# A change to a kernel

A Trainium2 kernel in raw Bass. Each change is traced through the code before it is run; then its result is given, and at the end why.

## The inputs

From the reference program:

~~~python
kernel_name = 'mk_conv_preact_d2_conv_nhwc256_313a43'
~~~

The reference program's inputs, by name, type and shape:

~~~text
x: float32 [4, 128, 128, 256]
L0_conv_ln_g: float32 [256]
L0_conv_ln_b: float32 [256]
L0_conv_in_proj_w: float32 [1024, 256]
L0_conv_conv_w: float32 [512, 4]
L0_conv_conv_b: float32 [512]
L0_conv_x_proj_w: float32 [48, 512]
L0_conv_dt_proj_w: float32 [512, 16]
L0_conv_dt_proj_b: float32 [512]
L0_conv_A_log: float32 [512, 16]
L0_conv_D: float32 [512]
L0_conv_out_proj_w: float32 [256, 512]
L0_conv_proj_w: float32 [256, 256]
L0_conv_proj_b: float32 [256]
L0_conv_skip_scale: float32 [1]
L1_conv_wg: float32 [3, 3, 256]
L1_conv_wg1: float32 [3, 3, 256]
L1_conv_g_gamma: float32 [256]
L1_conv_g_beta: float32 [256]
L1_conv_g_mean: float32 [256]
L1_conv_g_var: float32 [256]
L1_conv_g1_gamma: float32 [256]
L1_conv_g1_beta: float32 [256]
L1_conv_g1_mean: float32 [256]
L1_conv_g1_var: float32 [256]
L1_conv_out_gamma: float32 [256]
L1_conv_out_beta: float32 [256]
L1_conv_out_mean: float32 [256]
L1_conv_out_var: float32 [256]
~~~

## The kernel

This version passes the check below. Parts that the changes do not touch are left out, as marked.

~~~python
import numpy as np
import concourse.bass as bass
from concourse import mybir
from contextlib import ExitStack
F32 = mybir.dt.float32
BF16 = mybir.dt.bfloat16
U8 = mybir.dt.uint8
ALU = mybir.AluOpType
ACT = mybir.ActivationFunctionType
P = 128
T = 512
LEAD = 2
GN_EPS0, LN_EPS = 1e-5, 1e-5
GROUPS = 32
SERIES_BELOW = 2.0 ** -6
class Signal:
    def __init__(self, sem, per):
        self.sem, self.per = sem, per
    def of(self, t, k):
        return t * self.per + (LEAD * self.per + k)
def token_mixer(nc, a, debug=False):
    x = a["x"]
    B, H, W, C = x.shape
    L = H * W
    NCH = L // T
    Q = T // P
    KC = C // P
    DI = a["in_proj_wT"].shape[1] // 2
    KD = DI // P
    N = a["A_log"].shape[1]
    R = a["dt_proj_wT"].shape[0]
    DT0 = 3 * 2 * N
    TAPS = a["conv_w"].shape[1]
    HALO = TAPS - 1
# ... lines 35 to 38 left out
    with ctx:
        def sb(name, shape, dt=F32):
            return ctx.enter_context(nc.sbuf_tensor(name, shape, dt))
        def signal(name, per):
            s = Signal(ctx.enter_context(nc.semaphore(name)), per)
            signals.append(s)
            return s
        def sem(name):
            return ctx.enter_context(nc.semaphore(name))
# ... lines 48 to 55 left out
        in_w = sb("in_w", [P, KC, 2 * DI])
# ... lines 57 to 97 left out
        with (
# ... lines 99 to 104 left out
            nc.psum_tensor("stat_psum", [P, 2, 512], F32) as stat_psum,
# ... lines 106 to 114 left out
        ):
# ... lines 116 to 128 left out
            def _(dve):
                nc.vector.memset(zeros[:], 0.0)
                nc.vector.memset(minus_half[:], -0.5).then_inc(const_ready, 1)
                for b in range(B):
# ... lines 133 to 148 left out
                    nc.vector.tensor_tensor(stat_diff[:], stat_mv[:, 0, :], stat_mean[:], ALU.subtract).then_inc(stat_step, 1)
                    dve.wait_ge(stat_step, done + 3)
                    nc.vector.tensor_tensor(stat_diff[:], stat_diff[:], stat_diff[:], ALU.mult).then_inc(stat_step, 1)
                    dve.wait_ge(stat_step, done + 4)
                    nc.vector.tensor_tensor(stat_diff[:], stat_diff[:], stat_mv[:, 1, :], ALU.add).then_inc(stat_step, 1)
# ... lines 154 to 156 left out
                    nc.vector.tensor_scalar(stat_rstd[:], stat_psum[:, 1, 0:GROUPS], GN_EPS0, None, ALU.add).then_inc(stat_step, 1)
                    dve.wait_ge(stat_pow, b + 1)
                    nc.vector.tensor_copy(gn_scale[:, b, :], stat_rstd[:])
                    nc.vector.scalar_tensor_tensor(gn_shift[:, b, :], stat_mean[:], -1.0, stat_rstd[:],
                                                   ALU.mult, ALU.mult).then_inc(stat_step, 1)
# ... lines 162 to 178 left out
            def _(act):
                act.wait_ge(loaded, 16 * len(loads))
                nc.scalar.activation(decay[:], a_log[:], ACT.Exp).then_inc(act_ready, 1)
# ... lines 182 to 190 left out
def mixer_layer(nc, a, ctx, env):
    (B, L, NCH, Q, KC, C, DI, KD, N, R, DT0, TAPS, HALO, x_tok, x1_dram) = (
        env[k] for k in "B L NCH Q KC C DI KD N R DT0 TAPS HALO x_tok x1_dram".split())
    (ident, select, in_w, xp_w, dt_w, out_w, proj_w, conv_w, conv_b, dt_b, skip_D, decay, ln_g, ln_b,
     proj_b, skip_ident, zeros, minus_half, gn_scale, gn_shift, x1_mv) = (
        env[k] for k in ("ident select in_w xp_w dt_w out_w proj_w conv_w conv_b dt_b skip_D decay ln_g ln_b "
                         "proj_b skip_ident zeros minus_half gn_scale gn_shift x1_mv").split())
    def sb(name, shape, dt=F32):
        return ctx.enter_context(nc.sbuf_tensor(name, shape, dt))
    signals = []
    def signal(name, per):
        s = Signal(ctx.enter_context(nc.semaphore(name)), per)
        signals.append(s)
        return s
    xt = sb("xt", [P, Q, C])
    gy = sb("gy", [P, Q, C])
    gn_now = sb("gn_now", [P, 2, 32])
    eps = sb("eps", [P, Q])
    held = sb("held", [P, 2])
    bn1 = sb("bn1", [P, Q, 6])
    mv1 = sb("mv1", [P, Q, 2])
# ... lines 212 to 218 stand in the diff
    large = sb("large", [P, KD, T], U8)
    delta = sb("delta", [P, 2, KD, T])
    du = sb("du", [P, 2, KD, T])
    dtT = sb("dtT", [P, T])
    bc_high = sb("bc_high", [DT0, T], BF16)
    bc_mid = bc_high
    bc_rest = dtT[0:DT0, :]
    bc3 = sb("bc3", [DT0, 2, T], BF16)
    dA = sb("dA", [P, 2, KD, T + 1])
    hh = sb("hh", [P, 2, KD, T + 1])
    hc = sb("hc", [P, 2, KD, T])
    carry = sb("carry", [P, N, KD])
    xr = sb("xr", [P, Q, C])
    z2 = sb("z2", [P, Q, C])
    bn2 = sb("bn2", [P, Q, 6])
    mv2 = sb("mv2", [P, Q, 2])
    rstd2 = sb("rstd2", [P, Q])
    z2T = sb("z2T", [P, KC, T])
    x1 = sb("x1", [P, KC, T])
    x1_bn = sb("x1_bn", [P, 2 * NCH, 6])
    x1_batch = sb("x1_batch", [P, 2])
    y_ps = ctx.enter_context(nc.psum_tensor("y_ps", [P, KD, T], F32))
    B_ps = ctx.enter_context(nc.psum_tensor("B_ps", [P, T], F32))
    C_ps = ctx.enter_context(nc.psum_tensor("C_ps", [P, T], F32))
    G = ctx.enter_context(nc.psum_tensor("G", [P, 2, T], F32))
# ... lines 244 to 247 left out
    ln1_mv = signal("ln1_mv", 1)
    ln1_eps = signal("ln1_eps", 1)
    ln1_rstd = signal("ln1_rstd", 1)
# ... lines 251 to 259 stand in the diff
    dt_evac = signal("dt_evac", 1)
    bc_split = signal("bc_split", 1)
    bc_step = signal("bc_step", 3)
# ... lines 263 to 274 stand in the diff
    carry_zeroed = signal("carry_zeroed", 1)
    B_ready = signal("B_ready", N)
    C_ready = signal("C_ready", N)
    dBu_done = signal("dBu_done", N)
    scan_done = signal("scan_done", N)
# ... lines 280 to 287 stand in the diff
    ln2_rstd = signal("ln2_rstd", 1)
    ln2_norm = signal("ln2_norm", 1)
    z2_T = signal("z2_T", 1)
# ... lines 291 to 293 left out
    x1_evac = signal("x1_evac", 2)
    x1_stored = signal("x1_stored", 16)
    x1_stats = signal("x1_stats", 1)
# ... lines 297 to 302 stand in the diff
            t0 = b * NCH
            front(b, 0, t0, 0, alone=True)
            period(b, 0, t0, 0, has_back=False, has_front=True)
            with eng.Fori(0, NCH // 2 - 1) as i:
                period(b, i * 2 + 1, t0 + i * 2 + 1, 1, has_back=True, has_front=True)
                period(b, i * 2 + 2, t0 + i * 2 + 2, 0, has_back=True, has_front=True)
            period(b, NCH - 1, t0 + NCH - 1, 1, has_back=True, has_front=False)
            back(b, NCH - 1, t0 + NCH - 1, 1)
    def wait(eng, sig, t, k):
        eng.wait_ge(sig.sem, sig.of(t, k))
    @block.sync
    def _(sp):
        for s in signals:
            sp.sem_inc(s.sem, LEAD * s.per)
        def front(b, j, t, par, alone=False):
            wait(sp, gn_scaled, t - 1, 1)
            sp.dma_start(xt[:], x_tok[b, bass.ds(j * T, T), :].rearrange("(q p) c -> p q c", p=P)
# ... lines 320 to 335 left out
        def back(b, j, t, par):
            load_residual(b, j, t)
            store(b, j, t)
# ... lines 339 to 341 left out
    def _(pool):
# ... lines 343 to 345 left out
        def rstd(t, mv, out, got_mv, eps_added, done):
            wait(pool, got_mv, t, 1)
            nc.gpsimd.tensor_tensor(out[:], mv[:, :, 1], eps[:], ALU.add).then_inc(eps_added.sem, 1)
            wait(pool, eps_added, t, 1)
            nc.gpsimd.tensor_tensor(out[:], out[:], minus_half[:, 0:Q], ALU.pow).then_inc(done.sem, 1)
        def groups(tile):
            return tile[:].rearrange("p q (g c) -> p q g c", g=GROUPS)
        def per_group(tile):
            return tile.unsqueeze(3).broadcast_to([P, Q, GROUPS, C // GROUPS])
        def front_norm(b, t):
            wait(pool, x_loaded, t, 16)
            wait(pool, xn_T, t - 1, 1)
            nc.gpsimd.tensor_tensor(groups(gy), groups(xt), per_group(gn_now[:, 0:1]),
                                    ALU.mult).then_inc(gn_scaled.sem, 1)
# ... lines 360 to 394 stand in the diff
        act.wait_ge(zeroed, 1)
# ... lines 396 to 402 stand in the diff
                wait(act, scan_done, t - 1, N - 1 + n)
            for m in range(KD):
                last = nc.scalar.activation(dA[:, buf, m, 1:T + 1], delta[:, par, m], ACT.Exp,
                                            scale=decay[:, m, n:n + 1])
            last.then_inc(dA_ready.sem, 1)
            if n >= 2:
                wait(act, hC_done, t, n - 1)
                wait(act, carry_saved, t, n - 1)
            else:
                wait(act, hC_done, t - 1, N - 1 + n)
                wait(act, carry_saved, t - 1, N - 1 + n)
            nc.scalar.copy(hh[:, buf, :, 0], carry[:, n, :]).then_inc(carry_loaded.sem, 1)
            if n:
                save_carry(t, n - 1)
        def save_carry(t, n):
            wait(act, scan_done, t, n + 1)
            wait(act, carry_loaded, t, n + 1)
            nc.scalar.copy(carry[:, n, :], hh[:, n % 2, :, T]).then_inc(carry_saved.sem, 1)
        def front_xn(t, par):
            wait(act, xn_T, t, 1)
            for k in range(KC):
                nc.scalar.activation(xnT[:, par, k], G[:, k], ACT.Identity, bias=ln_b[:, k:k + 1],
# ... lines 425 to 449 stand in the diff
            nc.scalar.copy(dtT[DT0:DT0 + R, :], G[DT0:DT0 + R, 0]).then_inc(dt_evac.sem, 1)
            nc.scalar.copy(bc3[0:2 * N, par], G[0:2 * N, 0])
            nc.scalar.copy(bc_high[:], G[0:DT0, 0]).then_inc(bc_split.sem, 1)
        def front_dt(t, par, m0, m1):
            for m in range(m0, m1):
                wait(act, dtp_mm, t, m + 1)
# ... lines 456 to 468 stand in the diff
                nc.scalar.activation(z2T[:, k], G[:, k], ACT.Identity, bias=ln_b[:, k:k + 1],
                                     scale=ln_g[:, k:k + 1]).then_inc(z2_evac.sem, 1)
        def back_x1(t):
            wait(act, x1_stored, t - 1, 16)
            wait(act, x1_stats, t - 1, 1)
            for k in range(KC):
                wait(act, x1_mm, t, k + 1)
                nc.scalar.activation(x1[:, k], G[:, k], ACT.Identity, bias=proj_b[:, k:k + 1]
                                     ).then_inc(x1_evac.sem, 1)
        def front(b, j, t, par, alone=False):
            wait(act, carry_saved, t - 1, N)
            nc.scalar.copy(carry[:].rearrange("p n k -> p (n k)"), zeros[:]).then_inc(carry_zeroed.sem, 1)
# ... lines 481 to 524 stand in the diff
                wait(dve, hC_done, t, n - 1)
            else:
                wait(dve, carry_saved, t - 1, N - 1 + n)
# ... lines 528 to 539 stand in the diff
                wait(dve, y_acc, t, n - 1)
            else:
                wait(dve, y_acc, t - 1, N - 1 + n)
            nc.vector.tensor_tensor(hc[:, buf], hh[:, buf, :, 1:T + 1],
                                    C_ps[:].unsqueeze(1).broadcast_to([P, KD, T]), ALU.mult).then_inc(hC_done.sem, 1)
        def hold():
            nc.vector.memset(held[:, 0:1], 0.0)
        def moments(t, src, bn, mv, stats, got_mv):
            for q in range(Q):
                last = nc.vector.bn_stats(bn[:, q, :], src(q))
            last.then_inc(stats.sem, 1)
            wait(dve, stats, t, 1)
            hold()
            for q in range(Q):
                last = nc.vector.bn_aggr(mv[:, q, :], bn[:, q, :])
            last.then_inc(got_mv.sem, 1)
        def front_moments(t):
            wait(dve, gn_done, t, 1)
            moments(t, lambda q: gy[:, q, :], bn1, mv1, ln1_stats, ln1_mv)
        def front_norm(t):
            wait(dve, ln1_rstd, t, 1)
            for q in range(Q):
# ... lines 562 to 576 stand in the diff
            wait(dve, bc_split, t, 1)
            nc.vector.tensor_tensor(bc_rest, G[0:DT0, 0], bc_high[:], ALU.subtract).then_inc(bc_step.sem, 1)
            wait(dve, bc_step, t, 1)
            nc.vector.tensor_copy(bc_mid[:], bc_rest).then_inc(bc_step.sem, 1)
            nc.vector.tensor_copy(bc3[2 * N:4 * N, par], dtT[2 * N:4 * N, :])
# ... lines 582 to 609 stand in the diff
            for k in range(KC):
                last = nc.vector.bn_stats(x1_bn[:, bass.ds(j * 2 + k, 1), :], x1[:, k])
            last.then_inc(x1_stats.sem, 1)
# ... lines 613 to 644 stand in the diff
            wait(dve, x1_stats, t, 1)
            hold()
            nc.vector.bn_aggr(x1_batch[:], x1_bn[:].rearrange("p n s -> p (n s)")).then_inc(x1_total, 1)
            dve.wait_ge(x1_total, b * 2 + 1)
            nc.vector.tensor_copy(x1_mv[:, :, bass.ds(b, 1)], x1_batch[:].unsqueeze(2)).then_inc(x1_total, 1)
            dve.wait_ge(x1_total, b * 2 + 2)
        batch(dve, front, period, back)
    @block.tensor
    def _(pe):
        def spread_B(t, par, n):
            if n == 0:
                wait(pe, bc_step, t, 3)
            wait(pe, dBu_done, t, n)
            nc.tensor.matmul(B_ps[:], select[:, n, :], bc3[:, par], start=True, stop=True).then_inc(B_ready.sem, 1)
# ... lines 659 to 661 left out
        def add_y(t, n):
            if n == 0:
                wait(pe, y_evac, t - 1, KD)
            wait(pe, hC_done, t, n + 1)
# ... lines 666 to 702 stand in the diff
                if m >= 2:
# ... lines 704 to 717 stand in the diff
                    last = nc.tensor.matmul(o, xs[:, par, m, q * P:(q + 1) * P], out_w[:, m, :],
                                            start=(m == 0), stop=(m == KD - 1))
                    for k in range(KC if m == 0 else 0):
                        nc.tensor.matmul(G[:, q // 2, (q % 2) * C + k * P:(q % 2) * C + (k + 1) * P],
# ... lines 722 to 731 stand in the diff
            last.then_inc(z2_T.sem, 1)
        def back_proj(t, k0, k1):
            if k0 == 0:
                wait(pe, z2_evac, t, 2)
                wait(pe, xr_loaded, t, 16)
            for k in range(k0, k1):
                for c in range(KC):
                    last = nc.tensor.matmul(G[:, k], proj_w[:, c, bass.ds(k, P, KC)], z2T[:, c],
                                            start=(c == 0), stop=(c == KC - 1))
                    for q in range(Q if c == 0 else 0):
                        nc.tensor.matmul(G[:, k, q * P:(q + 1) * P], xr[:, q, bass.ds(k, P, KC)], ident[:],
                                         start=False, stop=False, skip_group_check=True)
# ... lines 744 to 782 stand in the diff
K_STEPS, DT, BN_EPS, GN_EPS1 = 5, 0.2, 1e-3, 1e-5
ROWS = 4
def diffusion_layer(nc, a, ctx, ident, minus_half, x1_mv, B, H, W, C):
    KC = C // P
    NR = H // ROWS
    M = ROWS * W
    assert W == P and M == T and KC == 2 and NR % 2 == 0 and NR >= 6
# ... lines 790 to 792 left out
    def sb(name, shape, dt=F32):
        return ctx.enter_context(nc.sbuf_tensor(name, shape, dt))
    signals = []
    def signal(name, per):
        s = Signal(ctx.enter_context(nc.semaphore(name)), per)
        signals.append(s)
        return s
    def wait(eng, sig, t, k):
        eng.wait_ge(sig.sem, sig.of(t, k))
# ... lines 802 to 814 left out
    with (
        nc.psum_tensor("g2_psum", [P, 2, 512], F32) as g2_psum,
# ... lines 817 to 821 left out
    ):
# ... lines 823 to 827 left out
        def _(dve):
# ... lines 829 to 833 left out
            nc.vector.tensor_scalar(bn_s[:], bn_in[:, :, 3, :], BN_EPS, None, ALU.add).then_inc(c_step, 1)
            dve.wait_ge(c_pow, 1)
            nc.vector.tensor_tensor(bn_s[:], bn_s[:], bn_in[:, :, 0, :], ALU.mult).then_inc(c_step, 1)
            dve.wait_ge(c_step, 2)
            nc.vector.tensor_tensor(bn_b[:], bn_in[:, :, 2, :], bn_s[:], ALU.mult).then_inc(c_step, 1)
            dve.wait_ge(c_step, 3)
            nc.vector.tensor_tensor(bn_b[:], bn_in[:, :, 1, :], bn_b[:], ALU.subtract).then_inc(c_step, 1)
# ... lines 841 to 846 left out
            nc.vector.tensor_tensor(g2_var[:], x1_mv[:, 0, :], g2_mean[:], ALU.subtract).then_inc(c_step, 1)
            dve.wait_ge(c_step, 6)
            nc.vector.tensor_tensor(g2_var[:], g2_var[:], g2_var[:], ALU.mult).then_inc(c_step, 1)
            dve.wait_ge(c_step, 7)
            nc.vector.tensor_tensor(g2_var[:], g2_var[:], x1_mv[:, 1, :], ALU.add).then_inc(c_step, 1)
            dve.wait_ge(c_mean, 2)
            nc.vector.tensor_scalar(g2_scale[:], g2_psum[:, 1, 0:B], GN_EPS1, None, ALU.add).then_inc(c_step, 1)
# ... lines 854 to 862 left out
        def _(pool):
            half = minus_half[:, 0:3 * KC].rearrange("p (a k) -> p a k", k=KC)
            pool.wait_ge(c_step, 1)
            nc.gpsimd.tensor_tensor(bn_s[:], bn_s[:], half, ALU.pow).then_inc(c_pow, 1)
# ... lines 867 to 960 left out
        def prep(b, r, u, par, top=False, bottom=False):
# ... lines 962 to 980 left out
        def period(b, r, u, par, finishes, prepares, bottom=False):
# ... lines 982 to 988 left out
    def _(act):
        def norm(b, u, par):
            scale, bias = g2_now[:, 0:1], g2_now[:, 1:2]
# ... lines 992 to 1004 left out
        def squares(u):
            wait(act, sob, u, 4)
            nc.scalar.activation(flat(gy[:]), flat(gy[:]), ACT.Square, scale=0.5)
            nc.scalar.activation(flat(gx[:]), flat(gx[:]), ACT.Square, scale=0.5).then_inc(squared.sem, 1)
        def fluxes(u, conv):
# ... lines 1010 to 1015 left out
            for k in range(KC):
                scale, bias = bn_s[:, conv, k:k + 1], bn_b[:, conv, k:k + 1]
# ... lines 1018 to 1026 left out
        def finish_relu(u):
            wait(act, h_done, u, K_STEPS)
            wait(act, fo_T, u - 1, 1)
            for k in range(KC):
                last = nc.scalar.activation(fo[:, k], hb[:, (K_STEPS - 1) % 3, k, :, 1:W + 1], ACT.Relu,
                                            bias=bn_b[:, 2, k:k + 1], scale=bn_s[:, 2, k:k + 1])
# ... lines 1033 to 1039 left out
        def prep(b, r, u, par, top=False, bottom=False):
            nc.scalar.copy(g2_now[:, 0:1], g2_scale[:, bass.ds(b, 1)])
            nc.scalar.copy(g2_now[:, 1:2], g2_shift[:, bass.ds(b, 1)]).then_inc(batch_norm, 1)
# ... lines 1043 to 1050 left out
        def period(b, r, u, par, finishes, prepares, bottom=False):
# ... lines 1052 to 1063 left out
    def _(pool):
        tt = nc.gpsimd.tensor_tensor
        def sums(u):
# ... lines 1067 to 1070 left out
            tt(sum_w[:].rearrange(rows), left, right, ALU.add).then_inc(sums_done.sem, 1)
            tt(dif_w[:].rearrange(rows), right, left, ALU.subtract).then_inc(sums_done.sem, 1)
        def old_factor(u, par):
            wait(pool, coef, u, 9)
            tt(flat(c_old[:, par]), flat(dd[:]), flat(dbx[:]), ALU.subtract).then_inc(old_done.sem, 1)
            wait(pool, old_done, u, 1)
            tt(flat(c_old[:, par]), flat(c_old[:, par]), flat(dby[:]), ALU.subtract).then_inc(old_done.sem, 1)
        def channel_factors(u, par):
# ... lines 1079 to 1082 left out
            tt(flat(dv[:]), flat(dd[:]), flat(ay[:]), ALU.mult).then_inc(dv_done.sem, 1)
# ... lines 1084 to 1087 left out
            tt(c_same[:, par, 1], dby[:, 1], dv[:, 1], ALU.subtract).then_inc(dv_done.sem, 1)
        def sources(u, par):
# ... lines 1090 to 1093 left out
            tt(src2[:], c_old[:, par], fsrc, ALU.mult).then_inc(src_steps.sem, 1)
            wait(pool, e2_done, u, 4)
            wait(pool, acc_done, u - 1, 1)
            tt(src1[:], c_own[:, par], fsrc, ALU.mult).then_inc(src_steps.sem, 1)
            wait(pool, src_steps, u, 2)
            tt(flat(src2[:]), flat(src2[:]), flat(src[:, par]), ALU.add).then_inc(src_steps.sem, 1)
            wait(pool, src_steps, u, 3)
            tt(flat(src1[:]), flat(src1[:]), flat(src2[:]), ALU.add).then_inc(src_steps.sem, 1)
        def old_term(u, par, it):
# ... lines 1103 to 1108 left out
            tt(q_old[:], c_old[:, par], state(par, it - 1)[:, :, :, 1:W + 1], ALU.mult).then_inc(q_old_done.sem, 1)
            wait(pool, q_old_done, u, 2 * (it - 2) + 1)
            tt(flat(q_old[:]), flat(q_old[:]), flat(src[:, par]), ALU.add).then_inc(q_old_done.sem, 1)
        def add_residual(u):
            wait(pool, fo_done, u, 1)
            wait(pool, xres_loaded, u, 16)
            tt(flat(fo[:]), flat(fo[:]), flat(xres[:]), ALU.add).then_inc(added.sem, 1)
        def prep(b, r, u, par, top=False, bottom=False):
# ... lines 1117 to 1122 left out
        def period(b, r, u, par, finishes, prepares, bottom=False):
# ... lines 1124 to 1138 left out
    def _(dve):
        tt, stt, ts = nc.vector.tensor_tensor, nc.vector.scalar_tensor_tensor, nc.vector.tensor_scalar
        def step(u, par, it):
# ... lines 1142 to 1151 left out
            tt(q_left[:], c_left[:, par], h[:, :, :, 0:W], ALU.mult).then_inc(q_left_done.sem, 1)
            tt(q_right[:], c_right[:, par], h[:, :, :, 2:W + 2], ALU.mult).then_inc(q_right_done.sem, 1)
            if it:
                tt(q_own[:], c_own[:, par], h[:, :, :, 1:W + 1], ALU.mult).then_inc(q_own_done.sem, 1)
# ... lines 1156 to 1159 left out
            tt(flat(q_moved[:]), flat(c_moved[:, par]), flat(moved_ps[:]), ALU.mult).then_inc(q_moved_done.sem, 1)
            wait(dve, q_moved_done, u, 2 * it + 1)
            wait(dve, q_same_done, u, it + 1)
            tt(flat(q_moved[:]), flat(q_moved[:]), flat(q_same[:]), ALU.add).then_inc(q_moved_done.sem, 1)
# ... lines 1164 to 1172 left out
            tt(new[:, :, :, 1:W + 1], acc_ps[:], q_moved[:], ALU.add).then_inc(h_done.sem, 1)
# ... lines 1174 to 1179 left out
        def sobel(u):
# ... lines 1181 to 1184 left out
            stt(sum_w[:].rearrange(rows), sn[:, :, :, 1:W + 1].rearrange(rows), 2.0, sum_w[:].rearrange(rows),
                ALU.mult, ALU.add).then_inc(sob.sem, 1)
            tt(flat(gx[:]), flat(dif_w[:, :, 0:ROWS]), flat(dif_w[:, :, 2:ROWS + 2]), ALU.add).then_inc(sob.sem, 1)
            wait(dve, sob, u, 1)
            tt(flat(gy[:]), flat(sum_w[:, :, 2:ROWS + 2]), flat(sum_w[:, :, 0:ROWS]), ALU.subtract).then_inc(sob.sem, 1)
            wait(dve, sob, u, 2)
            stt(flat(gx[:]), flat(dif_w[:, :, 1:ROWS + 1]), 2.0, flat(gx[:]), ALU.mult, ALU.add).then_inc(sob.sem, 1)
        def diffusivities(u):
            wait(dve, squared, u, 1)
            ts(gy[:], gy[:], 1.0, None, ALU.add).then_inc(coef.sem, 1)
            ts(gx[:], gx[:], 1.0, None, ALU.add).then_inc(coef.sem, 1)
            wait(dve, coef, u, 2)
            tt(flat(pq[:]), flat(gy[:]), flat(gx[:]), ALU.mult).then_inc(coef.sem, 1)
            tt(flat(den[:]), flat(gy[:]), flat(gx[:]), ALU.add).then_inc(coef.sem, 1)
            wait(dve, coef, u, 4)
            stt(flat(den[:]), flat(den[:]), 2 * DT, flat(pq[:]), ALU.mult, ALU.add).then_inc(coef.sem, 1)
# ... lines 1201 to 1205 left out
            tt(flat(dd[:]), flat(pq[:]), flat(den[:]), ALU.mult).then_inc(coef.sem, 1)
            stt(flat(dbx[:]), flat(gx[:]), 2 * DT, flat(den[:]), ALU.mult, ALU.mult).then_inc(coef.sem, 1)
            stt(flat(dby[:]), flat(gy[:]), 2 * DT, flat(den[:]), ALU.mult, ALU.mult).then_inc(coef.sem, 1)
# ... lines 1209 to 1232 left out
        def prep(b, r, u, par, top=False, bottom=False):
# ... lines 1234 to 1239 left out
        def period(b, r, u, par, finishes, prepares, bottom=False):
# ... lines 1241 to 1313 left out
        def prep(b, r, u, par, top=False, bottom=False):
# ... lines 1315 to 1320 left out
        def period(b, r, u, par, finishes, prepares, bottom=False):
# ... lines 1322 to 1334 left out
    N = 16
# ... lines 1336 to 1360 left out
def kernel(**inputs):
# ... lines 1362 to 1368 left out
    B, H, W, C = given["x"].shape
# ... lines 1370 to 1373 left out
~~~

## The check

Each version is built for the chip and then run in the instruction-level simulator with its race detector on. The run must end, and the outputs must be finite and agree with the reference within bounds. A version can fail by a data race, a semaphore race, a deadlock, NaN or inf, wrong values, a read of memory that it has not written, or a refusal by the build. The simulator fills memory that was never written with NaN and refuses most reads of bytes that still belong to an earlier tile. The race detector takes semaphore waits and drains, with what follows from them, as order. Queue order serves between TensorE's matmuls and transposes, except in the row-tile case below; on another engine it does not order a compute instruction's write after an earlier compute instruction's read, whatever the distance. It also counts as data races, when nothing orders them, two engines on one PSUM bank and 32-partition quadrant, reads included; two matmuls from different row tiles of one tiling mode into one bank and quadrant; and two Pool instructions in which different Q7 cores both read or both write the same 16 partitions, the cores being counted from each operand's start partition. A wait on an engine's compute instruction covers its earlier compute instructions. Most reads of SBUF or PSUM bytes last written under another tensor's name are refused, padding included.

## Change 1, to the kernel above

~~~diff
--- before.py
+++ after.py
@@ -212,7 +212,7 @@
     rstd1 = sb("rstd1", [P, Q])
     xnT = sb("xnT", [P, 2, KC, T])
     xi = sb("xi", [P, KD, HALO + T])
-    zs = sb("zs", [P, 2, KD, T])
+    zs = sb("zs", [P, KD, T])
     xs = sb("xs", [P, 2, KD, T])
     ta = sb("ta", [P, KD, T])
     tb = sb("tb", [P, KD, T])
@@ -251,9 +251,11 @@
     ln1_norm = signal("ln1_norm", 1)
     xn_T = signal("xn_T", 1)
     xn_evac = signal("xn_evac", 2)
-    xz_mm = signal("xz_mm", 2 * KD)
+    xi_mm = signal("xi_mm", KD)
+    z_mm = signal("z_mm", KD)
     halo_moved = signal("halo_moved", 1)
-    xz_evac = signal("xz_evac", 2 * KD)
+    xi_evac = signal("xi_evac", KD)
+    z_evac = signal("z_evac", KD)
     conv_step = signal("conv_step", KD * TAPS)
     xs_done = signal("xs_done", KD)
     xdbl_mm = signal("xdbl_mm", 1)
@@ -263,12 +265,13 @@
     bc_mid_done = signal("bc_mid_done", 2)
     dtp_mm = signal("dtp_mm", KD)
     dtp_evac = signal("dtp_evac", KD)
-    sp_exp = signal("sp_exp", 1)
-    sp_ln = signal("sp_ln", 1)
+    sp_exp = signal("sp_exp", 2)
+    sp_poly = signal("sp_poly", 2)
+    sp_ln = signal("sp_ln", 2)
     series = signal("series", 4)
-    chosen = signal("chosen", 2)
-    delta_done = signal("delta_done", 1)
-    du_done = signal("du_done", 1)
+    chosen = signal("chosen", 4)
+    delta_done = signal("delta_done", 2)
+    du_done = signal("du_done", 2)
     dA_ready = signal("dA_ready", N)
     carry_loaded = signal("carry_loaded", N)
     carry_saved = signal("carry_saved", N)
@@ -280,8 +283,9 @@
     hC_done = signal("hC_done", N)
     y_acc = signal("y_acc", N)
     y_evac = signal("y_evac", KD)
-    yg_done = signal("yg_done", 1)
+    yg_done = signal("yg_done", KD)
     outp_mm = signal("outp_mm", Q)
+    z2_copied = signal("z2_copied", Q)
     ln2_stats = signal("ln2_stats", 1)
     ln2_mv = signal("ln2_mv", 1)
     ln2_eps = signal("ln2_eps", 1)
@@ -297,6 +301,7 @@
     x1_total = ctx.enter_context(nc.semaphore("x1_total"))
     gn_batch = ctx.enter_context(nc.semaphore("gn_batch"))
     zeroed = ctx.enter_context(nc.semaphore("zeroed"))
+    halves = [slice(0, KD // 2), slice(KD // 2, KD)]
     block = ctx.enter_context(nc.Block())
     def batch(eng, front, period, back):
         with eng.Fori(0, B) as b:
@@ -360,35 +365,53 @@
             wait(pool, gn_scaled, t, 1)
             nc.gpsimd.tensor_tensor(groups(gy), groups(gy), per_group(gn_now[:, 1:2]),
                                     ALU.add).then_inc(gn_done.sem, 1)
+        def front_series(t, par):
+            for i, half in enumerate(halves):
+                wait(pool, sp_poly, t, i + 1)
+                nc.gpsimd.tensor_tensor(ta[:, half], ta[:, half], tb[:, half], ALU.mult).then_inc(series.sem, 1)
+                wait(pool, series, t, 2 * i + 1)
+                nc.gpsimd.tensor_tensor(ta[:, half], ta[:, half], du[:, par, half], ALU.add).then_inc(series.sem, 1)
+        def front_delta(t, par):
+            for i, half in enumerate(halves):
+                wait(pool, chosen, t, 2 * i + 2)
+                nc.gpsimd.tensor_tensor(delta[:, par, half], delta[:, par, half], ta[:, half],
+                                        ALU.add).then_inc(delta_done.sem, 1)
+            for i, half in enumerate(halves):
+                wait(pool, delta_done, t, i + 1)
+                nc.gpsimd.tensor_tensor(du[:, par, half], delta[:, par, half], xs[:, par, half],
+                                        ALU.mult).then_inc(du_done.sem, 1)
+        def front_rstd(t):
             rstd(t, mv1, rstd1, ln1_mv, ln1_eps, ln1_rstd)
-        def front_series(t, par):
-            e = du[:, par]
-            for k, (other, op) in enumerate(((e, ALU.mult), (e, ALU.mult), (e, ALU.add))):
-                wait(pool, series, t, k + 1)
-                nc.gpsimd.tensor_tensor(ta[:], ta[:], other, op).then_inc(series.sem, 1)
-            wait(pool, chosen, t, 2)
-            nc.gpsimd.tensor_tensor(delta[:, par], delta[:, par], ta[:], ALU.add).then_inc(delta_done.sem, 1)
-            wait(pool, delta_done, t, 1)
-            nc.gpsimd.tensor_tensor(du[:, par], delta[:, par], xs[:, par], ALU.mult).then_inc(du_done.sem, 1)
         def front(b, j, t, par, alone=False):
             nc.gpsimd.tensor_copy(gn_now[:, 0:1, :], gn_scale[:, bass.ds(b, 1), :])
             nc.gpsimd.tensor_copy(gn_now[:, 1:2, :], gn_shift[:, bass.ds(b, 1), :]).then_inc(gn_batch, 1)
             pool.wait_ge(gn_batch, b + 1)
             front_norm(b, t)
+            front_rstd(t)
             front_series(t, par)
+            front_delta(t, par)
         def gate(t, par):
-            wait(pool, y_evac, t, KD)
-            nc.gpsimd.tensor_tensor(xs[:, par], xs[:, par], zs[:, par], ALU.mult).then_inc(yg_done.sem, 1)
+            wait(pool, z_evac, t, KD)
+            for m in range(KD):
+                wait(pool, y_evac, t, m + 1)
+                nc.gpsimd.tensor_tensor(xs[:, par, m], xs[:, par, m], zs[:, m], ALU.mult).then_inc(yg_done.sem, 1)
+        def back_rstd(t):
+            rstd(t, mv2, rstd2, ln2_mv, ln2_eps, ln2_rstd)
         def period(b, j, t, par, has_back, has_front):
             if has_front:
                 front_norm(b, t + 1)
             if has_back:
-                rstd(t - 1, mv2, rstd2, ln2_mv, ln2_eps, ln2_rstd)
+                gate(t - 1, 1 - par)
+            if has_front:
+                front_rstd(t + 1)
+            if has_back:
+                back_rstd(t - 1)
             if has_front:
                 front_series(t + 1, 1 - par)
+                front_delta(t + 1, 1 - par)
+        def back(b, j, t, par):
             gate(t, par)
-        def back(b, j, t, par):
-            rstd(t, mv2, rstd2, ln2_mv, ln2_eps, ln2_rstd)
+            back_rstd(t)
         batch(pool, front, period, back)
     @block.scalar
     def _(act):
@@ -396,7 +419,7 @@
         def scan_step(t, par, n):
             buf = n % 2
             if n == 0:
-                wait(act, delta_done, t, 1)
+                wait(act, delta_done, t, 2)
             if n >= 2:
                 wait(act, scan_done, t, n - 1)
             else:
@@ -425,25 +448,28 @@
                                      scale=ln_g[:, k:k + 1]).then_inc(xn_evac.sem, 1)
         def front_halo(t, first):
             wait(act, conv_step, t - 1, KD * TAPS)
-            wait(act, xz_evac, t - 1, KD)
+            wait(act, xi_evac, t - 1, KD)
             if first:
                 nc.scalar.copy(xi[:, :, 0:HALO], zeros[:, 0:KD * HALO].rearrange("p (k h) -> p k h", h=HALO)
                                ).then_inc(halo_moved.sem, 1)
             else:
                 nc.scalar.copy(xi[:, :, 0:HALO], xi[:, :, T:T + HALO]).then_inc(halo_moved.sem, 1)
-        def front_xz(t, par, m0, m1):
+        def front_xi(t, m0, m1):
             if m0 == 0:
                 wait(act, halo_moved, t, 1)
             for m in range(m0, m1):
-                wait(act, xz_mm, t, m + 1)
-                if m < KD:
-                    nc.scalar.copy(xi[:, m, HALO:], G[:, m % 2]).then_inc(xz_evac.sem, 1)
-                else:
-                    nc.scalar.activation(zs[:, par, m - KD], G[:, m % 2], ACT.Silu).then_inc(xz_evac.sem, 1)
+                wait(act, xi_mm, t, m + 1)
+                nc.scalar.copy(xi[:, m, HALO:], G[:, m % 2]).then_inc(xi_evac.sem, 1)
+        def gate_silu(t, m0, m1):
+            if m0 == 0:
+                wait(act, yg_done, t - 1, KD)
+            for m in range(m0, m1):
+                wait(act, z_mm, t, m + 1)
+                nc.scalar.activation(zs[:, m], G[:, m % 2], ACT.Silu).then_inc(z_evac.sem, 1)
         def front_silu(t, par):
             wait(act, outp_mm, t - 2, Q)
             for m in range(KD):
-                wait(act, conv_step, t, KD * (TAPS - 1) + m + 1)
+                wait(act, conv_step, t, 2 * TAPS * (m // 2) + 2 * (TAPS - 1) + m % 2 + 1)
                 nc.scalar.activation(xs[:, par, m], ta[:, m], ACT.Silu).then_inc(xs_done.sem, 1)
         def front_bc(t, par):
             wait(act, xdbl_mm, t, 1)
@@ -456,13 +482,25 @@
                 v = G[:, (m + 1) % 2]
                 nc.scalar.activation(du[:, par, m], v, ACT.Abs, bias=dt_b[:, m:m + 1])
                 nc.scalar.activation(delta[:, par, m], v, ACT.Relu, bias=dt_b[:, m:m + 1]).then_inc(dtp_evac.sem, 1)
-        def front_softplus(t, par):
-            wait(act, dtp_evac, t, KD)
-            nc.scalar.activation(du[:, par], du[:, par], ACT.Exp, scale=-1.0).then_inc(sp_exp.sem, 1)
-            wait(act, sp_exp, t, 1)
-            nc.scalar.activation(ta[:], du[:, par], ACT.Copy, bias=-0.5, scale=1.0 / 3).then_inc(series.sem, 1)
-            wait(act, chosen, t - 1, 2)
-            nc.scalar.activation(tb[:], du[:, par], ACT.Ln, bias=1.0).then_inc(sp_ln.sem, 1)
+        def front_softplus(t, par, i):
+            half = halves[i]
+            wait(act, dtp_evac, t, KD // 2 * (i + 1))
+            nc.scalar.activation(du[:, par, half], du[:, par, half], ACT.Exp, scale=-1.0).then_inc(sp_exp.sem, 1)
+            wait(act, sp_exp, t, i + 1)
+            if i == 0:
+                wait(act, delta_done, t - 1, 2)
+                wait(act, xs_done, t, KD)
+            nc.scalar.activation(ta[:, half], du[:, par, half], ACT.Copy, bias=-0.5, scale=1.0 / 3)
+            nc.scalar.activation(tb[:, half], du[:, par, half], ACT.Square).then_inc(sp_poly.sem, 1)
+        def front_ln(t, par, i):
+            wait(act, series, t, 2 * i + 1)
+            nc.scalar.activation(tb[:, halves[i]], du[:, par, halves[i]], ACT.Ln, bias=1.0).then_inc(sp_ln.sem, 1)
+        def back_copy(t, q0, q1):
+            if q0 == 0:
+                wait(act, z2_T, t - 1, 1)
+            for q in range(q0, q1):
+                wait(act, outp_mm, t, q + 1)
+                nc.scalar.copy(z2[:, q, :], G[:, q // 2, (q % 2) * C:(q % 2 + 1) * C]).then_inc(z2_copied.sem, 1)
         def back_z2(t):
             wait(act, z2_T, t, 1)
             for k in range(KC):
@@ -481,44 +519,66 @@
             act.wait_ge(carry_zeroed.sem, b + (LEAD + 1))
             front_xn(t, par)
             front_halo(t, True)
-            front_xz(t, par, 0, 2 * KD)
+            front_xi(t, 0, KD)
             front_silu(t, par)
             front_bc(t, par)
-            front_dt(t, par, 0, KD)
-            front_softplus(t, par)
+            for i in range(2):
+                front_dt(t, par, 2 * i, 2 * i + 2)
+                front_softplus(t, par, i)
+            for i in range(2):
+                front_ln(t, par, i)
         def period(b, j, t, par, has_back, has_front):
             for n in range(N):
                 scan_step(t, par, n)
+                f, fp, u = t + 1, 1 - par, t - 1
+                if has_back:
+                    if n == 2:
+                        back_copy(u, 0, 2)
+                    if n == 3:
+                        back_copy(u, 2, 4)
                 if has_front:
-                    f, fp = t + 1, 1 - par
-                    if n == 3:
+                    if n == 4:
                         front_xn(f, fp)
                         front_halo(f, False)
-                    if 4 <= n < 4 + KD:
-                        front_xz(f, fp, 2 * (n - 4), 2 * (n - 4) + 2)
+                    if n == 5:
+                        front_xi(f, 0, 2)
+                    if n == 6:
+                        front_xi(f, 2, 4)
                     if n == 7:
                         front_silu(f, fp)
                     if n == 8:
                         front_bc(f, fp)
-                    if n == 9:
-                        front_dt(f, fp, 0, KD)
                     if n == 10:
-                        front_softplus(f, fp)
-                if has_back and n == 11:
-                    back_z2(t - 1)
-                if has_back and n == 12:
-                    back_x1(t - 1)
+                        front_dt(f, fp, 0, 2)
+                        front_softplus(f, fp, 0)
+                    if n == 11:
+                        front_dt(f, fp, 2, 4)
+                        front_softplus(f, fp, 1)
+                    if n == 12:
+                        front_ln(f, fp, 0)
+                    if n == 13:
+                        front_ln(f, fp, 1)
+                if n == 12:
+                    gate_silu(t, 0, 2)
+                if n == 13:
+                    gate_silu(t, 2, 4)
+                if has_back:
+                    if n == 14:
+                        back_z2(u)
+                    if n == 15:
+                        back_x1(u)
             save_carry(t, N - 1)
         def back(b, j, t, par):
+            back_copy(t, 0, Q)
             back_z2(t)
             back_x1(t)
         batch(act, front, period, back)
     @block.vector
     def _(dve):
-        def scan_step(t, par, n):
+        def make_dBu(t, par, n):
             buf = n % 2
             if n == 0:
-                wait(dve, du_done, t, 1)
+                wait(dve, du_done, t, 2)
             wait(dve, B_ready, t, n + 1)
             if n >= 2:
                 wait(dve, carry_saved, t, n - 1)
@@ -528,12 +588,16 @@
                 wait(dve, hC_done, t - 1, N - 1 + n)
             nc.vector.tensor_tensor(hh[:, buf, :, 1:T + 1], du[:, par],
                                     B_ps[:].unsqueeze(1).broadcast_to([P, KD, T]), ALU.mult).then_inc(dBu_done.sem, 1)
+        def scan(t, n):
+            buf = n % 2
             wait(dve, dA_ready, t, n + 1)
             wait(dve, carry_loaded, t, n + 1)
             wait(dve, dBu_done, t, n + 1)
             states = hh[:, buf].rearrange("p k t -> p (k t)")
             nc.vector.tensor_tensor_scan(states, dA[:, buf].rearrange("p k t -> p (k t)"), states, 0.0,
                                          ALU.mult, ALU.add).then_inc(scan_done.sem, 1)
+        def make_hC(t, n):
+            buf = n % 2
             wait(dve, C_ready, t, n + 1)
             wait(dve, scan_done, t, n + 1)
             if n >= 2:
@@ -562,15 +626,17 @@
                 last = nc.vector.tensor_scalar(gy[:, q, :], gy[:, q, :], mv1[:, q, 0:1], rstd1[:, q:q + 1],
                                                ALU.subtract, ALU.mult)
             last.then_inc(ln1_norm.sem, 1)
-        def front_conv(t):
-            wait(dve, delta_done, t - 1, 1)
-            for m in range(KD):
-                wait(dve, xz_evac, t, m + 1)
+        def front_conv(t, m0, m1):
+            if m0 == 0:
+                wait(dve, delta_done, t - 1, 2)
+            for m in range(m0, m1):
+                wait(dve, xi_evac, t, m + 1)
                 nc.vector.tensor_scalar(ta[:, m], xi[:, m, 0:T], conv_w[:, m, 0:1], conv_b[:, m:m + 1],
                                         ALU.mult, ALU.add).then_inc(conv_step.sem, 1)
+            first = m0 * TAPS
             for tap in range(1, TAPS):
-                for m in range(KD):
-                    wait(dve, conv_step, t, KD * (tap - 1) + m + 1)
+                for m in range(m0, m1):
+                    wait(dve, conv_step, t, first + (m1 - m0) * (tap - 1) + m - m0 + 1)
                     nc.vector.scalar_tensor_tensor(ta[:, m], xi[:, m, tap:tap + T], conv_w[:, m, tap:tap + 1],
                                                    ta[:, m], ALU.mult, ALU.add).then_inc(conv_step.sem, 1)
         def front_bc(t, par):
@@ -582,28 +648,28 @@
             wait(dve, bc_step, t, 2)
             nc.vector.tensor_tensor(bc3[4 * N:6 * N, par], dtT[4 * N:6 * N, :], bc_mid[4 * N:6 * N, :],
                                     ALU.subtract).then_inc(bc_step.sem, 1)
-        def front_choose(t, par):
-            wait(dve, sp_exp, t, 1)
-            nc.vector.tensor_scalar(large[:], du[:, par], SERIES_BELOW, None, ALU.is_ge).then_inc(chosen.sem, 1)
-            wait(dve, chosen, t, 1)
-            wait(dve, sp_ln, t, 1)
-            wait(dve, series, t, 4)
+        def front_choose(t, par, i):
+            half = halves[i]
+            wait(dve, sp_exp, t, i + 1)
+            nc.vector.tensor_scalar(large[:, half], du[:, par, half], SERIES_BELOW, None, ALU.is_ge).then_inc(chosen.sem, 1)
+            wait(dve, chosen, t, 2 * i + 1)
+            wait(dve, sp_ln, t, i + 1)
+            wait(dve, series, t, 2 * i + 2)
             hold()
-            nc.vector.copy_predicated(ta[:], large[:], tb[:]).then_inc(chosen.sem, 1)
+            nc.vector.copy_predicated(ta[:, half], large[:, half], tb[:, half]).then_inc(chosen.sem, 1)
         def y_out(t, par):
             wait(dve, y_acc, t, N)
             for m in range(KD):
                 nc.vector.scalar_tensor_tensor(xs[:, par, m], xs[:, par, m], skip_D[:, m:m + 1], y_ps[:, m],
                                                ALU.mult, ALU.add).then_inc(y_evac.sem, 1)
         def back_moments(t):
-            wait(dve, outp_mm, t, Q)
-            moments(t, lambda q: G[:, q // 2, (q % 2) * C:(q % 2 + 1) * C], bn2, mv2, ln2_stats, ln2_mv)
+            wait(dve, z2_copied, t, Q)
+            moments(t, lambda q: z2[:, q, :], bn2, mv2, ln2_stats, ln2_mv)
         def back_norm(t):
             wait(dve, ln2_rstd, t, 1)
-            wait(dve, z2_T, t - 1, 1)
             for q in range(Q):
-                last = nc.vector.tensor_scalar(z2[:, q, :], G[:, q // 2, (q % 2) * C:(q % 2 + 1) * C],
-                                               mv2[:, q, 0:1], rstd2[:, q:q + 1], ALU.subtract, ALU.mult)
+                last = nc.vector.tensor_scalar(z2[:, q, :], z2[:, q, :], mv2[:, q, 0:1], rstd2[:, q:q + 1],
+                                               ALU.subtract, ALU.mult)
             last.then_inc(ln2_norm.sem, 1)
         def back_stats(j, t):
             wait(dve, x1_evac, t, 2)
@@ -613,32 +679,45 @@
         def front(b, j, t, par, alone=False):
             front_moments(t)
             front_norm(t)
-            front_conv(t)
+            front_conv(t, 0, 2)
+            front_conv(t, 2, 4)
             front_bc(t, par)
-            front_choose(t, par)
+            front_choose(t, par, 0)
+            front_choose(t, par, 1)
         def period(b, j, t, par, has_back, has_front):
+            f, fp, u = t + 1, 1 - par, t - 1
+            make_dBu(t, par, 0)
             for n in range(N):
-                scan_step(t, par, n)
-                f, fp = t + 1, 1 - par
-                if has_back and n == 1:
-                    back_moments(t - 1)
-                if has_back and n == 2:
-                    back_norm(t - 1)
-                if has_back and n == 13:
-                    back_stats(j - 1, t - 1)
+                scan(t, n)
+                if has_back and n == 0:
+                    y_out(u, fp)
+                if n < N - 1:
+                    make_dBu(t, par, n + 1)
+                make_hC(t, n)
                 if has_front:
+                    if n == 0:
+                        front_moments(f)
                     if n == 1:
-                        front_moments(f)
-                    if n == 2:
                         front_norm(f)
+                    if n == 5:
+                        front_conv(f, 0, 2)
                     if n == 6:
-                        front_conv(f)
+                        front_conv(f, 2, 4)
                     if n == 8:
                         front_bc(f, fp)
-                    if n == 12:
-                        front_choose(f, fp)
+                    if n == 13:
+                        front_choose(f, fp, 0)
+                    if n == 14:
+                        front_choose(f, fp, 1)
+                if has_back:
+                    if n == 3:
+                        back_moments(u)
+                    if n == 4:
+                        back_norm(u)
+                    if n == 15:
+                        back_stats(j - 1, u)
+        def back(b, j, t, par):
             y_out(t, par)
-        def back(b, j, t, par):
             back_moments(t)
             back_norm(t)
             back_stats(j, t)
@@ -666,37 +745,49 @@
             for m in range(KD):
                 last = nc.tensor.matmul(y_ps[:, m], ident[:], hc[:, n % 2, m], start=(n == 0), stop=(n == N - 1))
             last.then_inc(y_acc.sem, 1)
-        def front_T(t, first, after_front):
+        def front_T(t, alone, after_back):
             wait(pe, ln1_norm, t, 1)
-            if first:
+            if alone:
                 wait(pe, x1_evac, t - 1, 2)
-            elif after_front:
+            elif after_back:
+                wait(pe, z2_copied, t - 2, Q)
+            else:
                 wait(pe, dtp_evac, t - 1, KD)
-            else:
-                wait(pe, ln2_norm, t - 2, 1)
             for k in range(KC):
                 for q in range(Q):
                     last = nc.tensor.transpose(G[:, k, q * P:(q + 1) * P], gy[:, q, k * P:(k + 1) * P], ident[:])
             last.then_inc(xn_T.sem, 1)
-        def front_xz(t, par, m0, m1):
+        def front_xi(t, par, m0, m1):
             for m in range(m0, m1):
                 if m < 2:
                     wait(pe, xn_evac, t, 2)
                 else:
-                    wait(pe, xz_evac, t, m - 1)
+                    wait(pe, xi_evac, t, m - 1)
                 for k in range(KC):
                     last = nc.tensor.matmul(G[:, m % 2], in_w[:, k, m * P:(m + 1) * P], xnT[:, par, k],
                                             start=(k == 0), stop=(k == KC - 1))
-                last.then_inc(xz_mm.sem, 1)
+                last.then_inc(xi_mm.sem, 1)
+        def gate_z(t, par, m0, m1, has_front):
+            for m in range(m0, m1):
+                if m >= 2:
+                    wait(pe, z_evac, t, m - 1)
+                elif has_front:
+                    wait(pe, dtp_evac, t + 1, KD)
+                else:
+                    wait(pe, z2_copied, t - 1, Q)
+                for k in range(KC):
+                    last = nc.tensor.matmul(G[:, m % 2], in_w[:, k, (KD + m) * P:(KD + m + 1) * P], xnT[:, par, k],
+                                            start=(k == 0), stop=(k == KC - 1))
+                last.then_inc(z_mm.sem, 1)
         def front_xdbl(t, par):
-            wait(pe, xz_evac, t, 2 * KD)
+            wait(pe, xi_evac, t, KD)
             for m in range(KD):
                 wait(pe, xs_done, t, m + 1)
                 last = nc.tensor.matmul(G[0:DT0 + R, 0], xp_w[:, m, :], xs[:, par, m], start=(m == 0), stop=(m == KD - 1))
             last.then_inc(xdbl_mm.sem, 1)
-        def front_dt(t):
+        def front_dt(t, m0, m1):
             wait(pe, dt_evac, t, 1)
-            for m in range(KD):
+            for m in range(m0, m1):
                 if m == 1:
                     wait(pe, bc_split, t, 1)
                     wait(pe, bc_step, t, 1)
@@ -704,14 +795,11 @@
                     wait(pe, dtp_evac, t, m - 1)
                 nc.tensor.matmul(G[:, (m + 1) % 2], dt_w[DT0:DT0 + R, m * P:(m + 1) * P], dtT[DT0:DT0 + R, :],
                                  start=True, stop=True).then_inc(dtp_mm.sem, 1)
-        def back_out(t, par, last_one, q0, q1):
+        def back_out(t, par, q0, q1):
             if q0 == 0:
-                wait(pe, yg_done, t, 1)
+                wait(pe, yg_done, t, KD)
                 wait(pe, x1_evac, t - 1, 2)
-                if last_one:
-                    wait(pe, dtp_evac, t, KD)
-                else:
-                    wait(pe, dtp_evac, t + 1, KD)
+                wait(pe, z_evac, t, KD)
             for q in range(q0, q1):
                 o = G[:, q // 2, (q % 2) * C:(q % 2 + 1) * C]
                 for m in range(KD):
@@ -722,10 +810,10 @@
                                          xnT[:, par, k, q * P:(q + 1) * P], skip_ident[:],
                                          start=False, stop=False, skip_group_check=True)
                 last.then_inc(outp_mm.sem, 1)
-        def back_T(t, after_front):
+        def back_T(t, after_z):
             wait(pe, ln2_norm, t, 1)
-            if after_front:
-                wait(pe, dtp_evac, t + 2, KD)
+            if after_z:
+                wait(pe, z_evac, t + 1, KD)
             for k in range(KC):
                 for q in range(Q):
                     last = nc.tensor.transpose(G[:, k, q * P:(q + 1) * P], z2[:, q, k * P:(k + 1) * P], ident[:])
@@ -744,39 +832,50 @@
                 last.then_inc(x1_mm.sem, 1)
         def front(b, j, t, par, alone=False):
             front_T(t, True, False)
-            front_xz(t, par, 0, 2 * KD)
+            front_xi(t, par, 0, KD)
             front_xdbl(t, par)
-            front_dt(t)
+            front_dt(t, 0, KD)
             spread_B(t, par, 0)
         def period(b, j, t, par, has_back, has_front):
-            f, fp = t + 1, 1 - par
+            f, fp, u = t + 1, 1 - par, t - 1
             for n in range(N):
                 spread_C(t, par, n)
+                if n < N - 1:
+                    spread_B(t, par, n + 1)
                 if n:
                     add_y(t, n - 1)
-                if n < N - 1:
-                    spread_B(t, par, n + 1)
                 if has_back:
-                    if n < 2:
-                        back_out(t - 1, 1 - par, False, 2 * n, 2 * n + 2)
-                    if n == 11:
-                        back_T(t - 1, has_front)
-                    if 12 <= n < 12 + KC:
-                        back_proj(t - 1, n - 12, n - 11)
+                    if n == 1:
+                        back_out(u, fp, 0, 2)
+                    if n == 2:
+                        back_out(u, fp, 2, 4)
                 if has_front:
                     if n == 3:
-                        front_T(f, False, not has_back)
-                    if 4 <= n < 4 + KD:
-                        front_xz(f, fp, 2 * (n - 4), 2 * (n - 4) + 2)
-                    if n == 8:
+                        front_T(f, False, has_back)
+                    if n == 4:
+                        front_xi(f, fp, 0, 2)
+                    if n == 5:
+                        front_xi(f, fp, 2, 4)
+                    if n == 7:
                         front_xdbl(f, fp)
                     if n == 9:
-                        front_dt(f)
+                        front_dt(f, 0, 2)
+                    if n == 10:
+                        front_dt(f, 2, 4)
+                if n == 11:
+                    gate_z(t, par, 0, 2, has_front)
+                if n == 12:
+                    gate_z(t, par, 2, 4, has_front)
+                if has_back:
+                    if n == 13:
+                        back_T(u, True)
+                    if n == 14:
+                        back_proj(u, 0, KC)
             add_y(t, N - 1)
             if has_front:
                 spread_B(f, fp, 0)
         def back(b, j, t, par):
-            back_out(t, par, True, 0, Q)
+            back_out(t, par, 0, Q)
             back_T(t, False)
             back_proj(t, 0, KC)
         batch(pe, front, period, back)
~~~

### Trace

1. Hunks in order.
 - Buffers: `zs` loses its parity axis.
 - Signals: `xz_*` split into `xi_*` and `z_*`. The softplus signals go to halves, `yg_done` to KD, and `z2_copied` (Q) and `sp_poly` are new.
 - Pool: series and delta run in halves, `gate` per m, rstd calls moved.
 - ACT: `front_xi`, `gate_silu`, half-wise softplus, `front_ln`, and a new `back_copy` from G to `z2`.
 - DVE: scan split in three, conv and choose in halves, `back_moments` and `back_norm` on `z2`, `y_out` moved to the next period.
 - PE: `front_T` waits changed, `gate_z` added, `back_out`, `back_T` and the schedule shifted.

2. Space. `zs` shrinks by KD*T*4 = 8192 bytes per partition with KD = 4. Nothing printed grows. Closed.

3. Conv counts. With KD = 4, each half gives 2*TAPS increments. The wait for tap 1, m=2 is `first + 2*0 + 0 + 1` = 2*TAPS+1, the first increment of half 1. For TAPS = 4, `front_silu` m=0 asks 2*3+0+1 = 7 and m=3 asks 8+6+1+1 = 16, each the last tap of that m. Counts agree.

4. Softplus halves. Does `Ln` overwrite `tb` before Pool has read the square? `front_ln` waits `series` 2i+1, the increment of `ta*tb`: half 0 gives 1 and 2, half 1 gives 3 and 4. Is `ta` changed while the series still needs it? `copy_predicated` waits `series` 2i+2. Does `du` change too early? Pool's `du` write follows `delta_done`, which follows `chosen` 2i+2, which waited both `sp_ln` and `series`. For the next tile, `ta` and `tb` writes on ACT wait `delta_done, t - 1, 2` and `xs_done, t, KD`. These closures are complete.

5. `zs` with one buffer. `gate_silu` m0=0 waits `yg_done, t - 1, KD`, so Pool has read all of the previous tile. The `gate` reader waits `z_evac, t, KD`. `xs` is written by `y_out` and then multiplied per m after `y_evac` m+1. Ordered.

6. Does the schedule deadlock in a middle period? PE n=1 holds at `yg_done(u, 4)`, needing `y_out(u)` on DVE n=0 and Pool's gate. `y_out` itself waits only `y_acc(u, N)`, given at the end of the previous PE period. PE n=3 needs `z2_copied` 4, which ACT gives at n=3 after `scan_done` 3 from DVE n=2. PE n=5 needs `xi_evac` 1 from ACT n=5, behind `scan_done` 5 from DVE n=4. PE n=11 needs `dtp_evac` 4 from ACT n=11, behind `scan_done` 11 from DVE n=10, whose `B_ready` came earlier since `spread_B(n+1)` now precedes. PE n=14 needs `z2_evac` 2 from ACT n=14, behind DVE n=13, which needs `sp_ln` 1 from ACT n=12. No cycle appears in the printed lines.

7. G handovers. `G` is [P, 2, T] fp32, so `G[:, 0]` and `G[:, 1]` are one 2 KiB bank each.
 - `front_T` after a back waits `z2_copied` Q.
 - In the first period it waits `dtp_evac(t-1, 4)`.
 - `front_xi` m=2 and m=3 wait `xi_evac` 1 and 2.
 - `front_dt` m=1 waits `bc_split` and `bc_step` 1, covering both readers of bank 0.
 - `gate_z` m<2 waits `dtp_evac(t+1, 4)`, or `z2_copied` in the last period, and m=2,3 wait `z_evac` 1 and 2.
 - `back_T` waits `z_evac` 4.
 The first write of each stage is guarded.

8. Inside the `back_out` stage, how do its writes meet the new reader? PE writes `o = G[:, q // 2, (q % 2) * C:(q % 2 + 1) * C]` with C = 256: q=0 is bank 0 columns 0 to 255, q=1 is bank 0 columns 256 to 511, and q=2 and q=3 share bank 1. `last.then_inc(outp_mm.sem, 1)` fires after each q, and PE goes straight on to q+1 with no wait between.
 The reader is now ACT: `wait(act, outp_mm, t, q + 1)` then `nc.scalar.copy(z2[:, q, :], G[:, q // 2, ...])`. At q=0 it passes once the first increment of the tile is in, and reads bank 0 on all four quadrants. PE may then be writing q=1, with 4 out-projection matmuls and 2 skip matmuls, into the same bank and all quadrants. The removed version read on DVE only after `outp_mm, t, Q`.

9. Does some other wait already put q=1 before ACT's q=0 copy? In a period, ACT reaches `back_copy(u, 0, 2)` at n=2 after `scan_step(t, par, 2)`. Its latest demand is `save_carry(t, 1)`, which waits `scan_done(t, 2)`. That scan needs `dBu_done` 2, from `B_ready` 2, issued by PE at n=0. It also follows `make_hC(t, 0)` on `C_ready` 1. PE issues q=0 and q=1 at n=1, after those. `z2_T(t-1)` is an older tile. So no chain reaches q=1.
 Does PE wait for ACT before q=1? Its waits in `back_out` are all under `if q0 == 0` and come before q=0. Neither direction is ordered.

10. In `back`, the case is plainer: ACT runs `back_copy(t, 0, Q)` beside PE's `back_out(t, par, 0, Q)`. Copies at q=0 and q=2 each overlap the matmuls of q=1 and q=3 in the same bank. The Trainium skill's PSUM page says a TensorE write against a ScalarE read in one bank and quadrant is a collision even for disjoint columns, and that semaphores must guard by bank rather than address.

11. Remaining places. `z2` written by ACT waits `z2_T(t-1)`. `back_moments` waits `z2_copied` Q. The in-place `back_norm` follows the `ln2_stats` wait and `ln2_rstd`. `xnT[:, fp]` is rewritten only after `xn_T(f)`, which PE gives after `back_out(u)` has read it. `gate_z` reads the other parity. These add no fault.

12. Weighing. No build refusal, deadlock or wrong count was found. The unordered pair, PE's q=1 writes against ACT's q=0 read in bank 0 (likewise q=3 and q=2 in bank 1), exists from the second period of the first batch onward, on every schedule. The forecast is a PSUM bank race reported there.

Verdict before the run: it fails with a data race (chance of passing: 4 in 100).

### Result

The version failed with a data race.

~~~text
PsumBankConflict: PSUM bank conflict (core 0): Activation READ(G) and the earlier PE WRITE(G) both use PSUM bank 6, partitions 0-31, and nothing orders them: the earlier instruction is PE instruction #181 and engine Activation is only synchronized with PE instructions through #175.
Prior Instruction I-5396 :  PE Matmult out=[dt.float32@G_set+256:[[1024, 128], [1, 256]]] in=[dt.float32@out_w_set+768:[[1024, 128], [1, 256]], dt.float32@xs_set+1664:[[4096, 128], [1, 128]]] start_tensor_calc=False stop_tensor_calc=True tile_size=(128, 128) tile_position=(0, 0)  update:S[outp_mm]++1
Current Instruction I-2471 : ACT TensorCopy wait:S[outp_mm]>=R[Activation_tmp_2468] out=[dt.float32@z2_set:[[1024, 128], [1, 256]]] in=[dt.float32@G_set:[[1024, 128], [1, 256]]]  update:S[z2_copied]++1
~~~

## Trying a fix

Steps 8 and 9 found this fault. ACT's copy of `G_set` columns 0 to 255, released by `outp_mm` at #175, meets PE #181 writing `G_set+256` in bank 6. The repair tried here holds each read until its bank's second `q` is finished.

~~~diff
--- before.py
+++ after.py
@@ -500,5 +500,5 @@
                 wait(act, z2_T, t - 1, 1)
             for q in range(q0, q1):
-                wait(act, outp_mm, t, q + 1)
+                wait(act, outp_mm, t, q // 2 * 2 + 2)
                 nc.scalar.copy(z2[:, q, :], G[:, q // 2, (q % 2) * C:(q % 2 + 1) * C]).then_inc(z2_copied.sem, 1)
         def back_z2(t):
~~~

The waits become 2, 2, 4, 4, so both groups of a bank are complete before ACT reads it, while PE may only be writing the other bank. PE gives counts 2 and 4 at n=1 and n=2 without needing `z2_copied` first, so no cycle arises. The other printed readers of `G` take whole banks. The remaining risk is a second fault, hidden behind this early stop, in the large reschedule or its left-out lines. Chance of passing: 84 in 100.

The patched version passed the check.

The pass confirms the cause and the waits of 2, 2, 4 and 4; the patched version was not run on a chip. The patch cures the fault, in `back` too, and gives up only the colliding overlap of one `q`'s copy with its bank's next matmuls. The forecast's "whole banks" is false: `front_bc` on DVE reads `G[0:DT0, 0]`, fewer partitions. No other printed place needs mending.

## Why change 1 failed

The deciding rule comes from the message and the Trainium skill's PSUM page: two engines on one bank and quadrant collide even at disjoint columns.

In the kernel before the change DVE read the out-projection's result in `G` only after `wait(dve, outp_mm, t, Q)`, so every `q` of both banks was finished.

A chip could be harmed wherever the two accesses overlap in time: that page reports an error notification and mostly wrong data for such a read.

The trace in hindsight. Steps 8 and 9 decided it and hold, and the message confirms the pair of q=1 against q=0. The same hazard for q=3 against q=2 in bank 1, and the case in `back` of step 10, follow from the printed lines but were not named by the run. The pass of the patched version supports, in the simulator, the closures of steps 3 to 7 and 11 on the softplus halves, single `zs`, deadlock order and `G` handovers, since it keeps those lines. The trace named no second fault, and none showed.

To carry over. When a PSUM read moves to another engine and its wait is relaxed from the whole group to one slice, check whether the next slices that the producer writes without waiting share that bank and a 32-partition quadrant; each such write must be ordered before the read or after it, whichever columns are read.
